# A change to a kernel

A Trainium2 kernel in raw Bass. Each change is traced through the code before it is run; then its result is given, and at the end why.

## The inputs

From the reference program:

~~~python
kernel_name = 'mk_cond_resid_d2_seqx_r4_1a746b'
_drawn_inputs = setup_inputs
def setup_inputs(seed: int=0):
    np.random.seed(seed)
    _w = jnp.asarray
    def _rec_inputs():
        import jax
        import jax.numpy as jnp
        _rk = jax.random.key(seed)
        x = -7.109e-05 + 0.9999 * jax.random.normal(jax.random.fold_in(_rk, 1), (32, 64, 512), jnp.float32)
        _lenS = 64 - jax.random.randint(jax.random.fold_in(_rk, 7), (32,), 0, max(1, 64 // 4) + 1, jnp.int32)
        _lenS2 = 64 - jax.random.randint(jax.random.fold_in(_rk, 8), (32,), 0, max(1, 64 // 4) + 1, jnp.int32)
        itok_B_1_198 = jax.random.randint(jax.random.fold_in(_rk, 11), (32,), 1, 199, jnp.int32)
        itok_B_0_6 = jax.random.randint(jax.random.fold_in(_rk, 12), (32,), 0, 7, jnp.int32)
        return (x, itok_B_1_198, itok_B_0_6)
    x, itok_B_1_198, itok_B_0_6 = _rec_inputs()
    def _L0_cond_setup():
        import jax, jax.numpy as jnp
        import numpy as np
        B, C, T = (128, 64, 512)
        S, D = (200, 64)
        key = jax.random.key(seed)
        k1, k2, k3 = jax.random.split(key, 3)
        x = jax.random.normal(k1, (B, C, T), dtype=jnp.float32)
        conditions = jax.random.randint(k2, (B,), 0, S, dtype=jnp.int64)
        weights = jax.random.normal(k3, (S, C, D), dtype=jnp.float32) / jnp.sqrt(jnp.float32(C))
        return {'x': x, 'conditions': conditions, 'weights': weights}
    _L0_cond_all = _L0_cond_setup()
    _L0_cond_in = {k: v for k, v in _L0_cond_all.items() if k in ('weights',)}
    del _L0_cond_all
    def _L1_cond_setup():
        import jax, jax.numpy as jnp
        import numpy as np
        B, T, D_IN, D_OUT = (16, 512, 512, 512)
        N_ADAPTERS, RANK = (8, 16)
        key = jax.random.key(seed)
        k_x, k_w, k_a, k_b, k_s, k_idx = jax.random.split(key, 6)
        x = jax.random.normal(k_x, (B, T, D_IN), dtype=jnp.float32)
        W = jax.random.normal(k_w, (D_OUT, D_IN), dtype=jnp.float32) * (1.0 / np.sqrt(D_IN))
        A = jax.random.normal(k_a, (N_ADAPTERS, RANK, D_IN), dtype=jnp.float32) * 0.02
        Bm = jax.random.normal(k_b, (N_ADAPTERS, D_OUT, RANK), dtype=jnp.float32) * 0.02
        scalings = jnp.ones((N_ADAPTERS,), dtype=jnp.float32)
        adapter_idx = jax.random.randint(k_idx, (B,), 0, N_ADAPTERS, dtype=jnp.int32)
        return {'x': x, 'W': W, 'A': A, 'Bm': Bm, 'scalings': scalings, 'adapter_idx': adapter_idx}
    _L1_cond_all = _L1_cond_setup()
    _L1_cond_in = {k: v for k, v in _L1_cond_all.items() if k in ('W', 'A', 'Bm', 'scalings')}
    del _L1_cond_all
    return {'x': x, 'itok_B_1_198': itok_B_1_198, 'itok_B_0_6': itok_B_0_6, 'L0_cond_weights': _L0_cond_in['weights'], 'L1_cond_W': _L1_cond_in['W'], 'L1_cond_A': _L1_cond_in['A'], 'L1_cond_Bm': _L1_cond_in['Bm'], 'L1_cond_scalings': _L1_cond_in['scalings']}
def setup_inputs(seed=0):
    import zlib
    import numpy as np
    out = dict(_drawn_inputs(seed))
    spreads = {'L1_cond_scalings': (1.0, 0.2)}
    factors = {}
    for name, (base, spread) in spreads.items():
        noise = np.random.default_rng([zlib.crc32(name.encode()), seed]).standard_normal(out[name].shape)
        drawn = base * np.exp(spread * noise) if base else spread * noise
        out[name] = jnp.asarray(drawn.astype(out[name].dtype))
    for name, factor in factors.items():
        out[name] = (out[name] * factor).astype(out[name].dtype)
    return out
~~~

## The kernel

This version passes the check below.

~~~python
from contextlib import ExitStack
import concourse.bass as bass
from concourse import mybir
def adapted_residual_kernel(nc, xt, heads, w0, head_a, head_b, head_c, head_d, w_late_t, a_t, b_t, out):
    fp32 = mybir.dt.float32
    fp32r = mybir.dt.float32r
    int32 = mybir.dt.int32
    ALU = mybir.AluOpType
    ACT = mybir.ActivationFunctionType
    ds = bass.ds
    EARLY = 3
    P, WIDTH = xt.shape[1:]
    TILES = xt.shape[0] + EARLY
    C = w0.shape[1]
    PER = P // C
    K = WIDTH // P
    ADAPTERS, RANK, OUT = b_t.shape
    AC = PER * RANK
    ROW = AC + OUT + AC
    HALF = (OUT + AC) // 2
    LATE = OUT - HALF
    BANK = 512
    GROUPS = 4
    XBUFS = 3
    BBUFS = 4
    WARM_UP = 8
    READ = 2
    LOW_V, LOW_B, LOW_U = 1, 2, 3
    PLAIN = 2
    AHEAD = 6
    FIRST = (AC, 0)
    A_BANK = (1, 0)
    A_AT = BANK - HALF
    Z_PARTS = (((BANK - HALF, 0, HALF), (0, HALF, OUT - HALF)),
               ((BANK - HALF + AC, 0, HALF - AC), (0, HALF - AC, HALF)))
    BANK_AT = (BANK - HALF, 0)
    HH, HL, LH = 0, 1, 2
    PRODUCTS = [(n, k) for n in (HH, LH, HL) for k in range(K)]
    LOW_X_LAST = [(n, k) for n in (HH, HL, LH) for k in range(K)]
    ROWS = (K - 1, *range(K // 2, K - 1), *range(0, K // 2))
    LOWER, UPPER = (0, K // 2), (K // 2, K)
    HEADS = (head_a, head_b, head_c, head_d)
    HEAD_AT = [sum(h.shape[1] for h in HEADS[:i]) for i in range(len(HEADS) + 1)]
    X_HALF = K // 2 * P
    W_AT = (HEAD_AT[0] + X_HALF, HEAD_AT[2])
    X_AT = ((HEAD_AT[0], HEAD_AT[2] + 2 * HALF), (HEAD_AT[1] + HALF, HEAD_AT[3]),
            (HEAD_AT[3] + X_HALF, HEAD_AT[3] + 2 * X_HALF))
    X1_STEP = X_AT[1][1] - X_AT[1][0]
    PIECES = (((0, HALF), LOWER), ((0, HALF), UPPER), ((HALF, OUT), UPPER), ((HALF, OUT), LOWER))
    DIAGONAL = ((1, 2 * P, HALF), (2, 0, P), (3, P, 2 * P), (1, HALF, 3 * P), (0, 3 * P, 4 * P))
    ADDED = (1, 3, 0, 5)
    BATCHES = ((0, 1), (1, 2)) + tuple((t, t + 2) for t in range(2, TILES, 2))
    BATCH_OF = [next(i for i, (a, b) in enumerate(BATCHES) if a <= t < b) for t in range(TILES)]
    ctx = ExitStack()
    with ctx:
        def sb(name, shape, dt):
            return ctx.enter_context(nc.sbuf_tensor(name, shape, dt))
        def ps(name, shape):
            return ctx.enter_context(nc.psum_tensor(name, shape, fp32))
        def sem(name):
            return ctx.enter_context(nc.semaphore(name))
        index_sb = sb("index_sb", [1, 2 * TILES * PER], int32)
        ident = sb("ident", [P, P], fp32)
        own_rank = sb("own_rank", [P, PER, RANK], fp32)
        group_sb = sb("group_sb", [P, GROUPS], fp32)
        warmed = sb("warmed", [1, 1], fp32)
        head = sb("head", [P, X_AT[1][0] + 2 * X1_STEP], fp32)
        w_late = sb("w_late", [P, K, LATE + AC], fp32)
        moving = sb("moving", [P, 2, K, ROW], fp32r)
        a_scales = sb("a_scales", [P, ADAPTERS * K * RANK + ADAPTERS], fp32)
        a_scaled = sb("a_scaled", [P, ADAPTERS, K * RANK], fp32)
        a_table = sb("a_table", [P, ADAPTERS, 2, K * RANK], fp32r)
        b_raw = sb("b_raw", [P, BBUFS, OUT], fp32)
        b_high = sb("b_high", [P, 2, OUT], fp32r)
        b_stack = sb("b_stack", [P, 2, OUT], fp32r)
        x_raw = sb("x_raw", [P, TILES - EARLY, WIDTH], fp32)
        x_high = sb("x_high", [P, XBUFS, WIDTH], fp32r)
        x_low = sb("x_low", [P, XBUFS, WIDTH], fp32r)
        w0_sb = sb("w0_sb", [P, TILES, P], fp32)
        w0_parts = sb("w0_parts", [P, TILES, 2, P], fp32r)
        low_rank = sb("low_rank", [P, 2, PER, RANK, GROUPS], fp32)
        own_low_rank = sb("own_low_rank", [P, PER, RANK], fp32)
        low_rank_parts = sb("low_rank_parts", [P, 2, PER, RANK, GROUPS], fp32r)
        v_high = sb("v_high", [P, 2, P], fp32r)
        v_rest = sb("v_rest", [P, P], fp32)
        v_stack = sb("v_stack", [P, 2, P], fp32r)
        z_high = sb("z_high", [P, 2, OUT], fp32r)
        z_low = sb("z_low", [P, 2, OUT], fp32r)
        z_plain = sb("z_plain", [P, PLAIN, OUT], fp32)
        out_sb = sb("out_sb", [P, TILES, OUT], fp32)
        z_ps = [ps(f"z_ps{i}", [P, 2, BANK]) for i in range(2)]
        out_ps = [ps(f"out_ps{i}", [P, OUT]) for i in range(2)]
        v_ps = [ps(f"v_ps{i}", [P, BANK]) for i in range(2)]
        index_loaded = sem("index_loaded")
        head_loaded = [sem(f"head_loaded{i}") for i in range(len(HEADS))]
        w_late_loaded = sem("w_late_loaded")
        x_loaded = [head_loaded[3]] + [sem(f"x_loaded{t}") for t in range(EARLY, TILES)]
        a_loaded = sem("a_loaded")
        b_loaded = [sem(f"b_loaded{i}") for i in range(BBUFS)]
        w0_loaded = [sem(f"w0_loaded{i}") for i in range(len(BATCHES))]
        ident_step = sem("ident_step")
        ident_ready = sem("ident_ready")
        own_rank_ready = sem("own_rank_ready")
        w0_preset = sem("w0_preset")
        w_diag = sem("w_diag")
        w_high_ready = sem("w_high_ready")
        w_low_ready = sem("w_low_ready")
        a_scaled_ready = sem("a_scaled_ready")
        a_high_ready = sem("a_high_ready")
        a_ready = sem("a_ready")
        raw_cols_ready = sem("raw_cols_ready")
        a_cols_ready = sem("a_cols_ready")
        b_high_ready = sem("b_high_ready")
        groups_ready = sem("groups_ready")
        b_stack_ready = sem("b_stack_ready")
        x_high_ready = sem("x_high_ready")
        x_low_ready = sem("x_low_ready")
        w0_high_ready = sem("w0_high_ready")
        w0_low_ready = sem("w0_low_ready")
        a_bank_done = sem("a_bank_done")
        w_bank_done = sem("w_bank_done")
        plain_bank_done = [sem(f"plain_bank_done{t}") for t in range(PLAIN)]
        plain_rank_ready = [sem(f"plain_rank_ready{t}") for t in range(PLAIN)]
        low_rank_ready = sem("low_rank_ready")
        rank_high_ready = sem("rank_high_ready")
        rank_parts_ready = sem("rank_parts_ready")
        v_rest_ready = sem("v_rest_ready")
        v_done = sem("v_done")
        v_high_ready = sem("v_high_ready")
        v_ready = sem("v_ready")
        z_plain_ready = [sem(f"z_plain_ready{t}") for t in range(PLAIN)]
        z_high_ready = [sem("z_high_a_ready"), sem("z_high_w_ready")]
        z_low_ready = [sem("z_low_a_ready"), sem("z_low_w_ready")]
        out_done = sem("out_done")
        out_ready = sem("out_ready")
        last_done = sem("last_done")
        last_ready = sem("last_ready")
        stored = sem("stored")
        a_raw = a_scales[:, 0:ADAPTERS * K * RANK].rearrange("p (a n) -> p a n", a=ADAPTERS)
        scale_sb = a_scales[:, ADAPTERS * K * RANK:]
        A_PART, W_PART = 0, 1
        def x_count(t):
            return {2: 1, 1: 2}.get(t, t)
        def x_block(t, k):
            at = X_AT[t][k // (K // 2)] + k % (K // 2) * P
            return head[:, at:at + P]
        def x_of(t):
            if t == 1:
                both = head[:, X_AT[1][0]:X_AT[1][0] + 2 * X1_STEP].rearrange("p (h n) -> p h n", h=2)
                return both[:, :, 0:X_HALF]
            return head[:, X_AT[t][0]:X_AT[t][0] + WIDTH] if t < EARLY else x_raw[:, t - EARLY, :]
        def x_part(parts, t):
            to = parts[:, t % XBUFS, :]
            return to.rearrange("p (h n) -> p h n", h=2) if t == 1 else to
        def w_rows(p):
            (c0, _), (k0, k1) = PIECES[p]
            if c0:
                return w_late[:, k0:k1, 0:LATE]
            return head[:, W_AT[p]:W_AT[p] + 2 * HALF].rearrange("p (k n) -> p k n", k=K // 2)
        def w_block(k, c0, c1):
            if c0 >= HALF:
                return w_late[:, k, c0 - HALF:c1 - HALF]
            at = W_AT[k // (K // 2)] + k % (K // 2) * HALF
            return head[:, at + c0:at + c1]
        block = ctx.enter_context(nc.Block())
        def read_indices(eng, kind, t, count, tiles):
            _, values = nc.values_load_multi_w_load_instructions(
                index_sb[0:1, PER * (TILES * kind + t):PER * (TILES * kind + t + tiles)], engines=(eng.engine,), min_val=0, max_val=count - 1)
            return [values[PER * i:PER * (i + 1)] for i in range(tiles)]
        def side(t):
            return 0 if t < PLAIN else t % 2
        def bank_of(t, part):
            return A_BANK[side(t)] if part == A_PART else 1 - A_BANK[side(t)]
        def z_part(t, part):
            bank = bank_of(t, part)
            at, col, n = Z_PARTS[side(t)][bank]
            return z_ps[t % 2][:, bank, at:at + n], col, n
        @block.sync
        def _(sync):
            def load_x(t):
                sync.dma_start(x_raw[:, t - EARLY, :], xt[t - EARLY]).then_inc(x_loaded[t - 2], 16)
            def load_b(which, t):
                if t >= BBUFS:
                    sync.wait_ge(b_stack_ready, t - BBUFS + 1)
                for s in range(PER):
                    sync.dma_start(b_raw[s * C:(s + 1) * C, t % BBUFS, :],
                                   b_t[ds(which[s], 1), :, :].rearrange("a r (g n) -> (a r) g n", g=1)
                                   .to_broadcast([RANK, GROUPS, OUT]),
                                   ).then_inc(b_loaded[t % BBUFS], 16)
            def store(t):
                sync.wait_ge(out_ready, t + 1)
                sync.dma_start(out[PER * t:PER * (t + 1), :, :].rearrange("s c l -> (s c) l"),
                               out_sb[:, t, :]).then_inc(stored, 16)
            sync.dma_start(index_sb[:], heads.rearrange("(a n) -> a n", a=1)).then_inc(index_loaded, 16)
            sync.dma_start(head[:, HEAD_AT[1]:HEAD_AT[2]], head_b).then_inc(head_loaded[1], 16)
            sync.dma_start(head[:, HEAD_AT[3]:HEAD_AT[4]], head_d).then_inc(head_loaded[3], 16)
            sync.dma_start(w_late[:, :, 0:LATE], w_late_t).then_inc(w_late_loaded, 16)
            sync.wait_ge(index_loaded, 16)
            which = read_indices(sync, 1, 0, ADAPTERS, 2 * READ)
            load_b(which[0], 0)
            load_b(which[1], 1)
            load_x(3)
            load_b(which[2], 2)
            load_x(4)
            load_b(which[3], 3)
            for t in range(4, TILES):
                if t % READ == 0:
                    which = read_indices(sync, 1, t, ADAPTERS, READ)
                if t > 4:
                    load_x(t)
                load_b(which[t % READ], t)
                if t >= AHEAD:
                    store(t - AHEAD)
            for t in range(TILES - AHEAD, TILES - 1):
                store(t)
            last = TILES - 1
            _, col, n = z_part(last, W_PART)
            sync.wait_ge(last_ready, 1)
            sync.dma_start(out[PER * last:, :, col:col + n].rearrange("s c l -> (s c) l"),
                           out_sb[:, last, col:col + n]).then_inc(stored, 16)
        @block.gpsimd
        def _(pool):
            nc.gpsimd.memset(ident[:], 0.0).then_inc(ident_step, 1)
            pool.wait_ge(ident_step, 1)
            nc.gpsimd.affine_select(out=ident[:], in_=ident[:], compare_op=ALU.not_equal, fill=1.0,
                                    base=0, pattern=[[-1, P]], channel_multiplier=1).then_inc(ident_ready, 1)
            def take_a(which, t):
                at = 0 if t % 2 and t > 1 else AC + OUT
                if t == 2:
                    pool.wait_ge(plain_bank_done[1], 1)
                if t >= PLAIN + 2:
                    pool.wait_ge(a_bank_done, t - 1 - PLAIN)
                for s in range(PER):
                    dst = moving[:, :, :, at + s * RANK:at + (s + 1) * RANK].rearrange("p h k r -> p (h k) r")
                    src = a_table[:, ds(which[s], 1), :, :].rearrange("p a h (k r) -> p (a h k) r", k=K)
                    nc.gpsimd.tensor_copy(dst, src.bitcast(fp32)).then_inc(a_cols_ready, 1)
            def add_w0(which, t):
                for s in range(PER):
                    pool.dma_start(w0_sb[s * C:(s + 1) * C, t, s * C:(s + 1) * C],
                                   w0[ds(which[s], 1), :, :].rearrange("a c d -> (a c) d"),
                                   accum_op=ALU.add).then_inc(w0_loaded[BATCH_OF[t]], 16)
            pool.wait_ge(index_loaded, 16)
            rows = read_indices(pool, 0, 0, w0.shape[0], 2 * READ)
            pool.wait_ge(w0_preset, 2)
            add_w0(rows[0], 0)
            add_w0(rows[1], 1)
            which = read_indices(pool, 1, 1, ADAPTERS, READ + 1)
            pool.wait_ge(a_ready, 1)
            take_a(which[0], 1)
            add_w0(rows[2], 2)
            add_w0(rows[3], 3)
            take_a(which[1], 2)
            take_a(which[2], 3)
            for t in range(4, TILES):
                if t % READ == 0:
                    rows = read_indices(pool, 0, t, w0.shape[0], READ)
                    which = read_indices(pool, 1, t, ADAPTERS, READ)
                    add_w0(rows[0], t)
                    if t + 1 < TILES:
                        add_w0(rows[1], t + 1)
                take_a(which[t % READ], t)
        @block.scalar
        def _(act):
            act.dma_start(head[:, HEAD_AT[0]:HEAD_AT[1]], head_a).then_inc(head_loaded[0], 16)
            act.dma_start(head[:, HEAD_AT[2]:HEAD_AT[3]], head_c).then_inc(head_loaded[2], 16)
            act.dma_start(a_scales[:], a_t).then_inc(a_loaded, 16)
            nc.scalar.activation(warmed[:], nc.const_aps.tensor(1.0, [1, 1], fp32), ACT.Copy)
            act.wait_ge(index_loaded, 16)
            first = read_indices(act, 1, 0, ADAPTERS, 1)
            def high_of_w(p):
                (c0, c1), (k0, k1) = PIECES[p]
                if p < 2:
                    act.wait_ge(head_loaded[0], 16)
                    act.wait_ge(head_loaded[p + 1], 16)
                else:
                    act.wait_ge(w_late_loaded, 16)
                if ADDED[p]:
                    act.wait_ge(w_diag, ADDED[p])
                nc.scalar.activation(moving[:, 0, k0:k1, AC + c0:AC + c1], w_rows(p),
                                     ACT.Copy).then_inc(w_high_ready, 1)
            def take_raw_a(t):
                at = LATE
                for s in range(PER):
                    dst = w_late[:, :, at + s * RANK:at + (s + 1) * RANK]
                    src = a_raw[:, ds(first[t][s], 1), :].rearrange("p a (k r) -> p (a k) r", k=K)
                    nc.scalar.activation(dst, src, ACT.Copy,
                                         scale=scale_sb[:, ds(first[t][s], 1)]).then_inc(raw_cols_ready, 1)
            def high_of_z(t, part):
                z, col, n = z_part(t, part)
                if part == A_PART:
                    act.wait_ge(low_rank_ready, t - PLAIN + 1)
                else:
                    act.wait_ge(w_bank_done, t + 1)
                if t >= PLAIN + 2:
                    act.wait_ge(out_done, t - 1)
                nc.scalar.activation(z_high[:, t % 2, col:col + n], z, ACT.Copy).then_inc(z_high_ready[part], 1)
            def take_z(t, part):
                z, col, n = z_part(t, part)
                if part == A_PART:
                    act.wait_ge(plain_rank_ready[t], 1)
                else:
                    act.wait_ge(w_bank_done, t + 1)
                nc.scalar.activation(z_plain[:, t, col:col + n], z, ACT.Copy).then_inc(z_plain_ready[t], 1)
            def high_of_b(t):
                act.wait_ge(b_loaded[t % BBUFS], 16 * PER * (t // BBUFS + 1))
                if t >= 2:
                    act.wait_ge(b_stack_ready, t - 1)
                nc.scalar.activation(b_high[:, t % 2, :], b_raw[:, t % BBUFS, :], ACT.Copy,
                                     scale=group_sb[:, LOW_B:LOW_B + 1]).then_inc(b_high_ready, 1)
            def high_of_x(t):
                if t == 1:
                    act.wait_ge(head_loaded[1], 16)
                    act.wait_ge(head_loaded[3], 16)
                else:
                    act.wait_ge(x_loaded[t - 2], 16)
                if t >= PLAIN + XBUFS:
                    act.wait_ge(w_bank_done, t - XBUFS + 1)
                nc.scalar.activation(x_part(x_high, t), x_of(t), ACT.Copy).then_inc(x_high_ready, 1)
            def high_of_v(t):
                act.wait_ge(v_done, t + 1)
                if t >= 2:
                    act.wait_ge(v_ready, t - 1)
                nc.scalar.activation(v_high[:, t % 2, :], v_ps[t % 2][:, 0:P], ACT.Copy,
                                     scale=group_sb[:, LOW_V:LOW_V + 1]).then_inc(v_high_ready, 1)
            def high_of_w0(i):
                first, end = BATCHES[i]
                act.wait_ge(w0_loaded[i], 16 * PER * (end - first))
                nc.scalar.activation(w0_parts[:, first:end, 0, :], w0_sb[:, first:end, :],
                                     ACT.Copy).then_inc(w0_high_ready, 1)
            def high_of_low_rank(t):
                act.wait_ge(low_rank_ready, t - PLAIN + 1)
                if t >= PLAIN + 2:
                    act.wait_ge(v_done, t - 1)
                each = own_low_rank[:].rearrange("p s (r g) -> p s r g", g=1).to_broadcast([P, PER, RANK, LOW_U])
                nc.scalar.activation(low_rank_parts[:, t % 2, :, :, 0:LOW_U], each, ACT.Copy).then_inc(rank_high_ready, 1)
            def take_out(t):
                act.wait_ge(out_done, t + 1)
                nc.scalar.activation(out_sb[:, t, :], out_ps[t % 2][:], ACT.Copy).then_inc(out_ready, 1)
            high_of_w(0)
            high_of_w(1)
            high_of_x(2)
            take_z(0, W_PART)
            act.wait_ge(a_loaded, 16)
            take_raw_a(0)
            take_z(1, W_PART)
            act.wait_ge(a_scaled_ready, 1)
            nc.scalar.activation(a_table[:, :, 0, :], a_scaled[:], ACT.Copy).then_inc(a_high_ready, 1)
            high_of_w(2)
            high_of_w(3)
            high_of_x(1)
            take_z(0, A_PART)
            high_of_z(2, W_PART)
            high_of_v(0)
            act.wait_ge(groups_ready, 2)
            high_of_b(0)
            high_of_x(3)
            high_of_b(1)
            take_z(1, A_PART)
            high_of_w0(BATCH_OF[2])
            high_of_v(1)
            take_out(0)
            high_of_low_rank(2)
            high_of_z(2, A_PART)
            high_of_x(4)
            high_of_v(2)
            high_of_b(2)
            take_out(1)
            last = TILES - 1
            for t in range(3, last):
                if t > 3:
                    high_of_z(t - 1, W_PART)
                if t + 2 < TILES:
                    high_of_x(t + 2)
                high_of_low_rank(t)
                high_of_z(t, A_PART)
                high_of_b(t)
                high_of_v(t)
                take_out(t - 1)
                if t % 2:
                    high_of_w0(BATCH_OF[t + 1])
            high_of_z(last - 1, W_PART)
            high_of_b(last)
            high_of_low_rank(last)
            high_of_z(last, A_PART)
            high_of_v(last)
            high_of_z(last, W_PART)
            take_out(last - 1)
            _, col, n = z_part(last, A_PART)
            act.wait_ge(out_done, last + 1)
            nc.scalar.activation(out_sb[:, last, col:col + n], out_ps[last % 2][:, 0:n],
                                 ACT.Copy).then_inc(out_ready, 1)
            act.wait_ge(out_ready, TILES)
            act.dma_start(out[PER * last:, :, col:col + n].rearrange("s c l -> (s c) l"),
                          out_sb[:, last, col:col + n]).then_inc(stored, 16)
            act.wait_ge(stored, 16 * (TILES + 1))
        @block.vector
        def _(dve):
            def add_diagonal(i):
                k, c0, c1 = DIAGONAL[i]
                if c0 >= HALF:
                    dve.wait_ge(w_late_loaded, 16)
                else:
                    dve.wait_ge(head_loaded[(0, 1, 2, 2)[k]], 16)
                diag = w_block(k, c0, c1)
                nc.vector.tensor_tensor(out=diag, in0=diag, in1=ident[:, c0 - ROWS[k] * P:c1 - ROWS[k] * P],
                                        op=ALU.add).then_inc(w_diag, 1)
            def low_of_x(t):
                dve.wait_ge(x_high_ready, x_count(t))
                nc.vector.tensor_tensor(out=x_part(x_low, t), in0=x_of(t),
                                        in1=x_part(x_high, t).bitcast(fp32),
                                        op=ALU.subtract).then_inc(x_low_ready, 1)
            def low_of_w(p):
                (c0, c1), (k0, k1) = PIECES[p]
                dve.wait_ge(w_high_ready, p + 1)
                nc.vector.tensor_tensor(out=moving[:, 1, k0:k1, AC + c0:AC + c1], in0=w_rows(p),
                                        in1=moving[:, 0, k0:k1, AC + c0:AC + c1].bitcast(fp32),
                                        op=ALU.subtract).then_inc(w_low_ready, 1)
            def low_of_w0(i):
                first, end = BATCHES[i]
                dve.wait_ge(w0_high_ready, i - BATCH_OF[PLAIN] + 1)
                nc.vector.tensor_tensor(out=w0_parts[:, first:end, 1, :], in0=w0_sb[:, first:end, :],
                                        in1=w0_parts[:, first:end, 0, :].bitcast(fp32),
                                        op=ALU.subtract).then_inc(w0_low_ready, 1)
            def low_of_z(t, part):
                z, col, n = z_part(t, part)
                dve.wait_ge(z_high_ready[part], t - PLAIN + 1)
                if t >= PLAIN + 2:
                    dve.wait_ge(out_done, t - 1)
                nc.vector.tensor_tensor(out=z_low[:, t % 2, col:col + n], in0=z,
                                        in1=z_high[:, t % 2, col:col + n].bitcast(fp32),
                                        op=ALU.subtract).then_inc(z_low_ready[part], 1)
            def low_of_b(t):
                dve.wait_ge(b_high_ready, t + 1)
                if t >= 2:
                    dve.wait_ge(out_done, t - 1)
                nc.vector.tensor_tensor(out=b_stack[:, t % 2, :], in0=b_raw[:, t % BBUFS, :],
                                        in1=b_high[:, t % 2, :].bitcast(fp32),
                                        op=ALU.subtract).then_inc(b_stack_ready, 1)
            def take_low_rank(t):
                if t < PLAIN:
                    dve.wait_ge(plain_bank_done[t], 1)
                else:
                    dve.wait_ge(a_bank_done, t - PLAIN + 1)
                if t >= PLAIN + 1:
                    dve.wait_ge(rank_parts_ready, t - PLAIN)
                u = z_ps[t % 2][:, A_BANK[side(t)], A_AT:A_AT + AC]
                if t < PLAIN:
                    each = u.rearrange("p (s r g) -> p s r g", s=PER, g=1).to_broadcast([P, PER, RANK, LOW_U])
                    own = own_rank[:].rearrange("p s (r g) -> p s r g", g=1).to_broadcast([P, PER, RANK, LOW_U])
                    nc.vector.tensor_tensor(out=low_rank[:, t, :, :, 0:LOW_U], in0=each, in1=own,
                                            op=ALU.mult).then_inc(plain_rank_ready[t], 1)
                else:
                    nc.vector.tensor_tensor(out=own_low_rank[:], in0=u.rearrange("p (s r) -> p s r", s=PER),
                                            in1=own_rank[:], op=ALU.mult).then_inc(low_rank_ready, 1)
            def low_of_low_rank(t):
                dve.wait_ge(rank_high_ready, t - PLAIN + 1)
                nc.vector.tensor_tensor(out=low_rank_parts[:, t % 2, :, :, LOW_U], in0=own_low_rank[:],
                                        in1=low_rank_parts[:, t % 2, :, :, 0].bitcast(fp32),
                                        op=ALU.subtract).then_inc(rank_parts_ready, 1)
            def low_of_v(t):
                dve.wait_ge(v_high_ready, t + 1)
                if t >= 2:
                    dve.wait_ge(out_done, t - 1)
                dst = v_stack[:, t % 2, :] if t < PLAIN else v_rest[:]
                nc.vector.tensor_tensor(out=dst, in0=v_ps[t % 2][:, 0:P], in1=v_high[:, t % 2, :].bitcast(fp32),
                                        op=ALU.subtract).then_inc(v_ready if t < PLAIN else v_rest_ready, 1)
                if t >= PLAIN:
                    dve.wait_ge(v_rest_ready, t - PLAIN + 1)
                    nc.vector.scalar_tensor_tensor(out=v_stack[:, t % 2, :], in0=v_ps[t % 2][:, P:2 * P],
                                                   scalar=group_sb[:, LOW_V:LOW_V + 1], in1=v_rest[:],
                                                   op0=ALU.mult, op1=ALU.add).then_inc(v_ready, 1)
            nc.vector.memset(own_rank[:], 0.0).then_inc(own_rank_ready, 1)
            nc.vector.memset(low_rank[:], 0.0).then_inc(own_rank_ready, 1)
            dve.wait_ge(own_rank_ready, 2)
            for s in range(PER):
                nc.vector.memset(own_rank[s * C:(s + 1) * C, s, :], 1.0).then_inc(own_rank_ready, 1)
            dve.wait_ge(ident_ready, 1)
            for g in (LOW_B, LOW_V):
                rows = ident[:].rearrange("p (a r g) -> p g a r", g=GROUPS, r=RANK)[:, g, :, :]
                nc.vector.tensor_reduce(out=group_sb[:, g:g + 1], in_=rows, axis=mybir.AxisListType.XY,
                                        op=ALU.add).then_inc(groups_ready, 1)
            for first, end in ((0, 2 * READ), (2 * READ, TILES)):
                every = ident[:].rearrange("p (a q) -> p a q", a=1).to_broadcast([P, end - first, P])
                nc.vector.tensor_copy(w0_sb[:, first:end, :], every).then_inc(w0_preset, 1)
            add_diagonal(0)
            add_diagonal(1)
            add_diagonal(2)
            low_of_w(0)
            low_of_w(1)
            low_of_x(2)
            dve.wait_ge(a_loaded, 16)
            every = scale_sb.rearrange("p (a q) -> p a q", q=1).to_broadcast([P, ADAPTERS, K * RANK])
            nc.vector.tensor_tensor(out=a_scaled[:], in0=a_raw, in1=every, op=ALU.mult).then_inc(a_scaled_ready, 1)
            add_diagonal(3)
            add_diagonal(4)
            dve.wait_ge(a_high_ready, 1)
            nc.vector.tensor_tensor(out=a_table[:, :, 1, :], in0=a_scaled[:],
                                    in1=a_table[:, :, 0, :].bitcast(fp32),
                                    op=ALU.subtract).then_inc(a_ready, 1)
            low_of_w(2)
            dve.wait_ge(own_rank_ready, 2 + PER)
            take_low_rank(0)
            low_of_w(3)
            low_of_x(1)
            low_of_v(0)
            low_of_z(2, W_PART)
            low_of_b(0)
            take_low_rank(1)
            low_of_x(3)
            low_of_b(1)
            low_of_v(1)
            low_of_w0(BATCH_OF[2])
            take_low_rank(2)
            low_of_low_rank(2)
            low_of_z(2, A_PART)
            low_of_x(4)
            low_of_v(2)
            low_of_b(2)
            last = TILES - 1
            for t in range(3, last):
                if t > 3:
                    low_of_z(t - 1, W_PART)
                take_low_rank(t)
                low_of_low_rank(t)
                low_of_z(t, A_PART)
                if t + 2 < TILES:
                    low_of_x(t + 2)
                low_of_b(t)
                low_of_v(t)
                if t % 2:
                    low_of_w0(BATCH_OF[t + 1])
            low_of_z(last - 1, W_PART)
            take_low_rank(last)
            low_of_low_rank(last)
            low_of_z(last, A_PART)
            low_of_b(last)
            low_of_v(last)
            low_of_z(last, W_PART)
            _, col, n = z_part(last, W_PART)
            dve.wait_ge(last_done, 1)
            nc.vector.tensor_copy(out_sb[:, last, col:col + n], v_ps[(last + 1) % 2][:, 0:n]).then_inc(last_ready, 1)
        @block.tensor
        def _(pe):
            def z_bank(t, part):
                bank = bank_of(t, part)
                return z_ps[t % 2][:, bank, BANK_AT[bank]:BANK_AT[bank] + HALF]
            def plain_products(t, part, ks):
                for n, k in ks:
                    w = w_late[:, k, :] if part == A_PART else w_block(k, 0, HALF)
                    last = nc.tensor.matmul(z_bank(t, part), x_block(t, k), w, start=(n == 0), stop=(n == K - 1))
                return last
            def products(t, part, which):
                at = FIRST[side(t)] + bank_of(t, part) * HALF
                for n, k in which:
                    x = x_low if n == LH else x_high
                    if t < PLAIN and (n, k) == (HL, 0):
                        pe.wait_ge(w_low_ready, len(PIECES))
                    if (n, k) == (HH, 0):
                        pe.wait_ge(x_high_ready, x_count(t))
                    if (n, k) == (LH, 0):
                        pe.wait_ge(x_low_ready, x_count(t))
                    last = nc.tensor.matmul(z_bank(t, part), x[:, t % XBUFS, k * P:(k + 1) * P],
                                            moving[:, int(n == HL), k, at:at + HALF],
                                            start=((n, k) == which[0] if t < PLAIN else (n, k) == PRODUCTS[0]),
                                            stop=((n, k) == which[-1] if t < PLAIN else (n, k) == PRODUCTS[-1]))
                return last
            def a_bank(t):
                pe.wait_ge(a_cols_ready, PER * t)
                if t - 2 < PLAIN:
                    pe.wait_ge(z_plain_ready[t - 2], 2)
                else:
                    pe.wait_ge(z_low_ready[A_PART], t - 1 - PLAIN)
                products(t, A_PART, PRODUCTS).then_inc(a_bank_done, 1)
            def w_bank(t, first, end):
                if first == 0 and t - 2 >= PLAIN:
                    pe.wait_ge(z_low_ready[W_PART], t - 1 - PLAIN)
                last = products(t, W_PART, PRODUCTS[first:end])
                if end == len(PRODUCTS):
                    last.then_inc(w_bank_done, 1)
            def weigh_low_rank(t):
                if t < PLAIN:
                    pe.wait_ge(plain_rank_ready[t], 1)
                    pe.wait_ge(w0_loaded[BATCH_OF[t]], 16 * PER)
                else:
                    pe.wait_ge(rank_parts_ready, t - PLAIN + 1)
                    pe.wait_ge(w0_low_ready, BATCH_OF[t] - BATCH_OF[PLAIN] + 1)
                if t >= 2:
                    pe.wait_ge(v_ready, t - 1)
                if t < PLAIN:
                    nc.tensor.matmul(v_ps[t][:, 0:P], low_rank[:, t].rearrange("p s r g -> p (s r g)"),
                                     w0_sb[:, t, :], start=True, stop=True).then_inc(v_done, 1)
                else:
                    nc.tensor.matmul(v_ps[t % 2][:, 0:2 * P],
                                     low_rank_parts[:, t % 2].rearrange("p s r g -> p (s r g)"),
                                     w0_parts[:, t].rearrange("p h n -> p (h n)"),
                                     start=True, stop=True).then_inc(v_done, 1)
            def add_low_rank(t, dst, col, n, stop):
                pe.wait_ge(v_ready, t + 1)
                pe.wait_ge(b_stack_ready, t + 1)
                return nc.tensor.matmul(dst, v_stack[:, t % 2, :], b_stack[:, t % 2, col:col + n],
                                        start=False, stop=stop)
            def plain_layer0(t):
                pe.wait_ge(w0_loaded[BATCH_OF[t]], 16 * PER)
                pe.wait_ge(z_plain_ready[t], 2)
                nc.tensor.matmul(out_ps[t % 2][:], w0_sb[:, t, :], z_plain[:, t, :], start=True, stop=False)
                add_low_rank(t, out_ps[t % 2][:], 0, OUT, True).then_inc(out_done, 1)
            def layer0(t, dst, col, n, parts):
                pe.wait_ge(w0_low_ready, BATCH_OF[t] - BATCH_OF[PLAIN] + 1)
                for part in parts:
                    pe.wait_ge(z_high_ready[part], t - PLAIN + 1)
                nc.tensor.matmul(dst, w0_parts[:, t, 0, :], z_high[:, t % 2, col:col + n], start=True, stop=False)
                nc.tensor.matmul(dst, w0_parts[:, t, 1, :], z_high[:, t % 2, col:col + n], start=False, stop=False)
                add_low_rank(t, dst, col, n, False)
                for part in parts:
                    pe.wait_ge(z_low_ready[part], t - PLAIN + 1)
                return nc.tensor.matmul(dst, w0_parts[:, t, 0, :], z_low[:, t % 2, col:col + n], start=False, stop=True)
            def whole_layer0(t):
                pe.wait_ge(out_ready, t - 1)
                layer0(t, out_ps[t % 2][:], 0, OUT, (A_PART, W_PART)).then_inc(out_done, 1)
            ones = nc.const_aps.tensor(1.0, [P, P], fp32)
            for _ in range(WARM_UP):
                nc.tensor.matmul(v_ps[1][:, 0:P], ones, ones, start=True, stop=True)
            in_turn = list(enumerate(range(K)))
            without_diagonal_first = list(enumerate((*range(K // 2, K), *reversed(range(K // 2)))))
            pe.wait_ge(head_loaded[0], 16)
            plain_products(0, W_PART, in_turn[:1])
            pe.wait_ge(head_loaded[1], 16)
            plain_products(1, W_PART, in_turn[:1])
            pe.wait_ge(w_diag, 1)
            plain_products(0, W_PART, in_turn[1:2])
            plain_products(1, W_PART, in_turn[1:2])
            pe.wait_ge(w_diag, 2)
            plain_products(0, W_PART, in_turn[2:3])
            pe.wait_ge(w_diag, 3)
            plain_products(0, W_PART, in_turn[3:]).then_inc(w_bank_done, 1)
            pe.wait_ge(head_loaded[3], 16)
            plain_products(1, W_PART, in_turn[2:]).then_inc(w_bank_done, 1)
            pe.wait_ge(z_plain_ready[0], 1)
            pe.wait_ge(w_high_ready, 2)
            w_bank(2, 0, K)
            pe.wait_ge(raw_cols_ready, PER)
            pe.wait_ge(w_late_loaded, 16)
            plain_products(0, A_PART, without_diagonal_first[:2])
            pe.wait_ge(w_diag, 4)
            plain_products(0, A_PART, without_diagonal_first[2:3])
            pe.wait_ge(w_diag, 5)
            plain_products(0, A_PART, without_diagonal_first[3:]).then_inc(plain_bank_done[0], 1)
            w_bank(2, K, 2 * K)
            pe.wait_ge(w_low_ready, 2)
            w_bank(2, 2 * K, 3 * K)
            weigh_low_rank(0)
            pe.wait_ge(w_high_ready, len(PIECES))
            pe.wait_ge(a_cols_ready, PER)
            products(1, A_PART, LOW_X_LAST).then_inc(plain_bank_done[1], 1)
            plain_layer0(0)
            weigh_low_rank(1)
            a_bank(2)
            plain_layer0(1)
            weigh_low_rank(2)
            last = TILES - 1
            for t in range(3, last):
                a_bank(t)
                w_bank(t, 0, 2 * K)
                whole_layer0(t - 1)
                weigh_low_rank(t)
                w_bank(t, 2 * K, 3 * K)
            a_bank(last)
            w_bank(last, 0, 2 * K)
            weigh_low_rank(last)
            w_bank(last, 2 * K, 3 * K)
            whole_layer0(last - 1)
            pe.wait_ge(out_ready, last - 1)
            _, col, n = z_part(last, A_PART)
            layer0(last, out_ps[last % 2][:, 0:n], col, n, (A_PART,)).then_inc(out_done, 1)
            pe.wait_ge(v_ready, last)
            _, col, n = z_part(last, W_PART)
            layer0(last, v_ps[(last + 1) % 2][:, 0:n], col, n, (W_PART,)).then_inc(last_done, 1)
def kernel(x, itok_B_1_198, itok_B_0_6, L0_cond_weights, L1_cond_W, L1_cond_A, L1_cond_Bm, L1_cond_scalings):
    import numpy as np
    import concourse.bacc as bacc
    from concourse import mybir as mb
    from concourse.bass_utils import run_bass_kernel_spmd
    n_adapters, rank, d_in = L1_cond_A.shape
    samples, c, _ = x.shape
    P = 128
    K = d_in // P
    per = P // c
    rows = [K - 1, *range(K // 2, K - 1), *range(0, K // 2)]
    out_w = np.asarray(L1_cond_W).shape[0]
    half = (out_w + per * rank) // 2
    xs = np.asarray(x).reshape(samples // per, P, K, P).transpose(0, 3, 2, 1)[:, :, rows, :]
    ws = np.asarray(L1_cond_W).T.reshape(K, P, out_w)[rows].transpose(1, 0, 2)
    def side_by_side(*parts):
        return np.concatenate([a.reshape(P, -1) for a in parts], axis=1)
    low, high = slice(0, K // 2), slice(K // 2, K)
    arrays = {
        "xt": xs[3:].reshape(samples // per - 3, P, d_in),
        "heads": np.concatenate([np.asarray(itok_B_1_198), np.asarray(itok_B_0_6)]),
        "w0": np.asarray(L0_cond_weights),
        "head_a": side_by_side(xs[0][:, low], ws[:, 0, :half]),
        "head_b": side_by_side(ws[:, 1, :half], xs[1][:, low]),
        "head_c": side_by_side(ws[:, high, :half], xs[0][:, high]),
        "head_d": side_by_side(xs[1][:, high], xs[2]),
        "w_late_t": ws[:, :, half:],
        "a_t": np.concatenate([
            np.asarray(L1_cond_A).reshape(n_adapters, rank, K, P)[:, :, rows].transpose(3, 0, 2, 1).reshape(
                P, n_adapters * K * rank),
            np.broadcast_to(np.asarray(L1_cond_scalings), (P, n_adapters))], axis=1),
        "b_t": np.asarray(L1_cond_Bm).transpose(0, 2, 1),
    }
    arrays = {name: np.ascontiguousarray(a) for name, a in arrays.items()}
    out_shape = np.asarray(x).shape
    nc = bacc.Bacc("TRN2", target_bir_lowering=False, num_devices=1)
    args = [nc.dram_tensor(name, a.shape, mb.dt.from_np(a.dtype), kind="ExternalInput").ap()
            for name, a in arrays.items()]
    args.append(nc.dram_tensor("out", out_shape, mb.dt.float32, kind="ExternalOutput").ap())
    adapted_residual_kernel(nc, *args)
    result = run_bass_kernel_spmd(nc, [arrays], core_ids=[0])
    return result.results[0]["out"]
~~~

## The check

Each version is built for the chip and then run in the instruction-level simulator with its race detector on. The run must end, and the outputs must be finite and agree with the reference within bounds. A version can fail by a data race, a semaphore race, a deadlock, NaN or inf, wrong values, a read of memory that it has not written, or a refusal by the build. The simulator fills memory that was never written with NaN and refuses most reads of bytes that still belong to an earlier tile.

## Change 1, to the kernel above

~~~diff
--- before.py
+++ after.py
@@ -23,7 +23,7 @@
     GROUPS = 4
     XBUFS = 3
     BBUFS = 4
-    WARM_UP = 8
+    WARM_UP = 7
     READ = 2
     LOW_V, LOW_B, LOW_U = 1, 2, 3
     PLAIN = 2
@@ -34,6 +34,7 @@
     Z_PARTS = (((BANK - HALF, 0, HALF), (0, HALF, OUT - HALF)),
                ((BANK - HALF + AC, 0, HALF - AC), (0, HALF - AC, HALF)))
     BANK_AT = (BANK - HALF, 0)
+    RAW_A = (AC + LATE, AC + LATE)
     HH, HL, LH = 0, 1, 2
     PRODUCTS = [(n, k) for n in (HH, LH, HL) for k in range(K)]
     LOW_X_LAST = [(n, k) for n in (HH, HL, LH) for k in range(K)]
@@ -65,7 +66,7 @@
         group_sb = sb("group_sb", [P, GROUPS], fp32)
         warmed = sb("warmed", [1, 1], fp32)
         head = sb("head", [P, X_AT[1][0] + 2 * X1_STEP], fp32)
-        w_late = sb("w_late", [P, K, LATE + AC], fp32)
+        w_late = sb("w_late", [P, K, AC + LATE + AC], fp32)
         moving = sb("moving", [P, 2, K, ROW], fp32r)
         a_scales = sb("a_scales", [P, ADAPTERS * K * RANK + ADAPTERS], fp32)
         a_scaled = sb("a_scaled", [P, ADAPTERS, K * RANK], fp32)
@@ -155,11 +156,11 @@
         def w_rows(p):
             (c0, _), (k0, k1) = PIECES[p]
             if c0:
-                return w_late[:, k0:k1, 0:LATE]
+                return w_late[:, k0:k1, AC:AC + LATE]
             return head[:, W_AT[p]:W_AT[p] + 2 * HALF].rearrange("p (k n) -> p k n", k=K // 2)
         def w_block(k, c0, c1):
             if c0 >= HALF:
-                return w_late[:, k, c0 - HALF:c1 - HALF]
+                return w_late[:, k, AC + c0 - HALF:AC + c1 - HALF]
             at = W_AT[k // (K // 2)] + k % (K // 2) * HALF
             return head[:, at + c0:at + c1]
         block = ctx.enter_context(nc.Block())
@@ -171,9 +172,14 @@
             return 0 if t < PLAIN else t % 2
         def bank_of(t, part):
             return A_BANK[side(t)] if part == A_PART else 1 - A_BANK[side(t)]
+        BORROWED = (PLAIN, W_PART)
         def z_part(t, part):
+            if (t, part) == BORROWED:
+                return out_ps[1][:, 0:HALF], 0, HALF
             bank = bank_of(t, part)
             at, col, n = Z_PARTS[side(t)][bank]
+            if t < PLAIN and part == A_PART and RAW_A[t] == 0:
+                at += AC
             return z_ps[t % 2][:, bank, at:at + n], col, n
         @block.sync
         def _(sync):
@@ -194,7 +200,8 @@
             sync.dma_start(index_sb[:], heads.rearrange("(a n) -> a n", a=1)).then_inc(index_loaded, 16)
             sync.dma_start(head[:, HEAD_AT[1]:HEAD_AT[2]], head_b).then_inc(head_loaded[1], 16)
             sync.dma_start(head[:, HEAD_AT[3]:HEAD_AT[4]], head_d).then_inc(head_loaded[3], 16)
-            sync.dma_start(w_late[:, :, 0:LATE], w_late_t).then_inc(w_late_loaded, 16)
+            sync.dma_start(a_scales[:], a_t).then_inc(a_loaded, 16)
+            sync.dma_start(w_late[:, :, AC:AC + LATE], w_late_t).then_inc(w_late_loaded, 16)
             sync.wait_ge(index_loaded, 16)
             which = read_indices(sync, 1, 0, ADAPTERS, 2 * READ)
             load_b(which[0], 0)
@@ -247,10 +254,10 @@
             which = read_indices(pool, 1, 1, ADAPTERS, READ + 1)
             pool.wait_ge(a_ready, 1)
             take_a(which[0], 1)
+            take_a(which[2], 3)
             add_w0(rows[2], 2)
             add_w0(rows[3], 3)
             take_a(which[1], 2)
-            take_a(which[2], 3)
             for t in range(4, TILES):
                 if t % READ == 0:
                     rows = read_indices(pool, 0, t, w0.shape[0], READ)
@@ -263,7 +270,6 @@
         def _(act):
             act.dma_start(head[:, HEAD_AT[0]:HEAD_AT[1]], head_a).then_inc(head_loaded[0], 16)
             act.dma_start(head[:, HEAD_AT[2]:HEAD_AT[3]], head_c).then_inc(head_loaded[2], 16)
-            act.dma_start(a_scales[:], a_t).then_inc(a_loaded, 16)
             nc.scalar.activation(warmed[:], nc.const_aps.tensor(1.0, [1, 1], fp32), ACT.Copy)
             act.wait_ge(index_loaded, 16)
             first = read_indices(act, 1, 0, ADAPTERS, 1)
@@ -279,7 +285,7 @@
                 nc.scalar.activation(moving[:, 0, k0:k1, AC + c0:AC + c1], w_rows(p),
                                      ACT.Copy).then_inc(w_high_ready, 1)
             def take_raw_a(t):
-                at = LATE
+                at = RAW_A[t]
                 for s in range(PER):
                     dst = w_late[:, :, at + s * RANK:at + (s + 1) * RANK]
                     src = a_raw[:, ds(first[t][s], 1), :].rearrange("p a (k r) -> p (a k) r", k=K)
@@ -339,9 +345,9 @@
             high_of_w(0)
             high_of_w(1)
             high_of_x(2)
-            take_z(0, W_PART)
             act.wait_ge(a_loaded, 16)
             take_raw_a(0)
+            take_z(0, W_PART)
             take_z(1, W_PART)
             act.wait_ge(a_scaled_ready, 1)
             nc.scalar.activation(a_table[:, :, 0, :], a_scaled[:], ACT.Copy).then_inc(a_high_ready, 1)
@@ -356,9 +362,9 @@
             high_of_x(3)
             high_of_b(1)
             take_z(1, A_PART)
+            take_out(0)
+            high_of_v(1)
             high_of_w0(BATCH_OF[2])
-            high_of_v(1)
-            take_out(0)
             high_of_low_rank(2)
             high_of_z(2, A_PART)
             high_of_x(4)
@@ -443,7 +449,8 @@
                     dve.wait_ge(a_bank_done, t - PLAIN + 1)
                 if t >= PLAIN + 1:
                     dve.wait_ge(rank_parts_ready, t - PLAIN)
-                u = z_ps[t % 2][:, A_BANK[side(t)], A_AT:A_AT + AC]
+                at = 0 if t < PLAIN and RAW_A[t] == 0 else A_AT
+                u = z_ps[t % 2][:, A_BANK[side(t)], at:at + AC]
                 if t < PLAIN:
                     each = u.rearrange("p (s r g) -> p s r g", s=PER, g=1).to_broadcast([P, PER, RANK, LOW_U])
                     own = own_rank[:].rearrange("p s (r g) -> p s r g", g=1).to_broadcast([P, PER, RANK, LOW_U])
@@ -503,8 +510,8 @@
             low_of_w(3)
             low_of_x(1)
             low_of_v(0)
+            low_of_b(0)
             low_of_z(2, W_PART)
-            low_of_b(0)
             take_low_rank(1)
             low_of_x(3)
             low_of_b(1)
@@ -542,11 +549,14 @@
         @block.tensor
         def _(pe):
             def z_bank(t, part):
+                if (t, part) == BORROWED:
+                    return out_ps[1][:, 0:HALF]
                 bank = bank_of(t, part)
                 return z_ps[t % 2][:, bank, BANK_AT[bank]:BANK_AT[bank] + HALF]
             def plain_products(t, part, ks):
                 for n, k in ks:
-                    w = w_late[:, k, :] if part == A_PART else w_block(k, 0, HALF)
+                    at = min(RAW_A[t], AC)
+                    w = w_late[:, k, at:at + LATE + AC] if part == A_PART else w_block(k, 0, HALF)
                     last = nc.tensor.matmul(z_bank(t, part), x_block(t, k), w, start=(n == 0), stop=(n == K - 1))
                 return last
             def products(t, part, which):
@@ -564,13 +574,13 @@
                                             start=((n, k) == which[0] if t < PLAIN else (n, k) == PRODUCTS[0]),
                                             stop=((n, k) == which[-1] if t < PLAIN else (n, k) == PRODUCTS[-1]))
                 return last
-            def a_bank(t):
-                pe.wait_ge(a_cols_ready, PER * t)
+            def a_bank(t, first):
+                pe.wait_ge(a_cols_ready, PER * max(t, 3))
                 if t - 2 < PLAIN:
                     pe.wait_ge(z_plain_ready[t - 2], 2)
                 else:
                     pe.wait_ge(z_low_ready[A_PART], t - 1 - PLAIN)
-                products(t, A_PART, PRODUCTS).then_inc(a_bank_done, 1)
+                products(t, A_PART, PRODUCTS[first:]).then_inc(a_bank_done, 1)
             def w_bank(t, first, end):
                 if first == 0 and t - 2 >= PLAIN:
                     pe.wait_ge(z_low_ready[W_PART], t - 1 - PLAIN)
@@ -602,7 +612,10 @@
             def plain_layer0(t):
                 pe.wait_ge(w0_loaded[BATCH_OF[t]], 16 * PER)
                 pe.wait_ge(z_plain_ready[t], 2)
+                if t % 2:
+                    pe.wait_ge(z_low_ready[W_PART], 1)
                 nc.tensor.matmul(out_ps[t % 2][:], w0_sb[:, t, :], z_plain[:, t, :], start=True, stop=False)
+            def plain_low_rank(t):
                 add_low_rank(t, out_ps[t % 2][:], 0, OUT, True).then_inc(out_done, 1)
             def layer0(t, dst, col, n, parts):
                 pe.wait_ge(w0_low_ready, BATCH_OF[t] - BATCH_OF[PLAIN] + 1)
@@ -635,9 +648,8 @@
             plain_products(0, W_PART, in_turn[3:]).then_inc(w_bank_done, 1)
             pe.wait_ge(head_loaded[3], 16)
             plain_products(1, W_PART, in_turn[2:]).then_inc(w_bank_done, 1)
-            pe.wait_ge(z_plain_ready[0], 1)
             pe.wait_ge(w_high_ready, 2)
-            w_bank(2, 0, K)
+            w_bank(2, 0, 2 * K)
             pe.wait_ge(raw_cols_ready, PER)
             pe.wait_ge(w_late_loaded, 16)
             plain_products(0, A_PART, without_diagonal_first[:2])
@@ -645,26 +657,30 @@
             plain_products(0, A_PART, without_diagonal_first[2:3])
             pe.wait_ge(w_diag, 5)
             plain_products(0, A_PART, without_diagonal_first[3:]).then_inc(plain_bank_done[0], 1)
-            w_bank(2, K, 2 * K)
             pe.wait_ge(w_low_ready, 2)
             w_bank(2, 2 * K, 3 * K)
             weigh_low_rank(0)
+            plain_layer0(0)
             pe.wait_ge(w_high_ready, len(PIECES))
             pe.wait_ge(a_cols_ready, PER)
             products(1, A_PART, LOW_X_LAST).then_inc(plain_bank_done[1], 1)
-            plain_layer0(0)
+            pe.wait_ge(a_cols_ready, 2 * PER)
+            pe.wait_ge(z_plain_ready[1], 1)
+            products(3, A_PART, PRODUCTS[:K])
+            plain_low_rank(0)
             weigh_low_rank(1)
-            a_bank(2)
+            a_bank(2, 0)
             plain_layer0(1)
+            plain_low_rank(1)
             weigh_low_rank(2)
             last = TILES - 1
             for t in range(3, last):
-                a_bank(t)
+                a_bank(t, K if t == 3 else 0)
                 w_bank(t, 0, 2 * K)
                 whole_layer0(t - 1)
                 weigh_low_rank(t)
                 w_bank(t, 2 * K, 3 * K)
-            a_bank(last)
+            a_bank(last, 0)
             w_bank(last, 0, 2 * K)
             weigh_low_rank(last)
             w_bank(last, 2 * K, 3 * K)
~~~

### Trace

1. The diff, in order.
 - `WARM_UP` 8 to 7: warm-up matmuls into `v_ps[1]`.
 - `RAW_A = (AC + LATE, AC + LATE)`, and `w_late` widened with W moved to `AC:AC + LATE` in the DMA, `w_rows` and `w_block`.
 - `BORROWED`: part (2, W) goes to `out_ps[1][:, 0:HALF]`, in `z_part` and `z_bank`.
 - The `a_t` load moves from the scalar to the sync queue.
 - Pool: `take_a` for tile 3 goes ahead of tile 2.
 - Scalar: `take_raw_a(0)` before `take_z(0, W_PART)`; `take_out(0)`, `high_of_v(1)`, `high_of_w0` reordered.
 - Vector: a conditional `at` in `take_low_rank`; `low_of_b(0)` before `low_of_z(2, W_PART)`.
 - Tensor: `a_bank(t, first)` with a new wait count, `plain_layer0` split, a wait on `z_low_ready[W_PART]`, one wait on `z_plain_ready[0]` removed, tile 3's A products issued early in part.

2. Constants: P=128, K=4, PER=2, RANK=16, AC=32, OUT=512, ROW=576, HALF=272, LATE=240, TILES=16. `RAW_A` is (272, 272). `w_late` has 304 columns: 0..31 unwritten, 32..271 from the DMA, 272..303 from `take_raw_a`. Does any reader touch 0..31? `plain_products` uses `at = min(272, 32)` = 32, so it reads 32..303. `w_rows` reads 32..271. `add_diagonal(3)` reaches 32..143 of k=1 and `add_diagonal(4)` 144..271 of k=0. The unwritten columns have no reader. Growth is 512 bytes per partition, too small to need a sum.

3. Both `RAW_A[t] == 0` branches are false, so `z_part(0, A_PART)` stays at bank 1, 0..239, and u stays at 240..271. Those are the columns where W and then raw A land. The layout agrees.

4. Borrowed bank. `products(2, W_PART, ...)` reads `moving` at 32+0*272 = 32..303, giving output columns 0..271; `z_part` returns column 0, count 272. These match. Who else uses `out_ps[1]`? The first is `plain_layer0(1)`, with `start=True`. It now waits `z_low_ready[W_PART]` >= 1, raised by `low_of_z(2, W_PART)`, which itself waits for `z_high_ready[W_PART]` >= 1. Scalar and vector reads are thus both over, one after the other, before the overwrite. The bank × quadrant collision rule of the Trainium skill's PSUM page is respected.

5. The removed `pe.wait_ge(z_plain_ready[0], 1)` guarded `z_ps[0]` bank 0 against tile 2's W part. The next writer of that bank is now tile 4's W part. Before it, `a_bank(2)` waits `z_plain_ready[0]` >= 2, which covers `take_z(0, W_PART)`. Tile 0's A products use bank 1, a different bank from the one `take_z(0, W_PART)` may be reading.

6. Early tile 3. `bank_of(3, A_PART)` = 0, so the HH products write `z_ps[1]` bank 0, last holding (1, W). Does `z_plain_ready[1]` >= 1 mean the W read? Scalar issues `take_z(1, W_PART)` far ahead of `take_z(1, A_PART)`, and the skill's PSUM page gives ScalarE a strict FIFO. The first increment is the W read. Meanwhile `take_low_rank(1)` and `take_z(1, A_PART)` read bank 1, not bank 0.

7. Operands of that call: `moving[:, 0, k, 0:272]`. A columns 0..31 come from `take_a` at=0 for tile 3; pool counts are tile 1 -> 2, tile 3 -> 4, tile 2 -> 6. The wait is 4. W columns are under `w_high_ready` >= 4. `x_high` slot 0 is under `x_high_ready` >= 3, from order 2, 1, 3. Does the earlier write of columns 0..31 hit a reader? Tile 2 W reads 32..303 and tile 1 A reads 304..575, so no.

8. `take_a` of tile 2 writes 544..575 behind `plain_bank_done[1]`, after tile 1's products. `a_bank(2, 0)` waits 2*max(2,3) = 6. `a_bank(3, K)` also waits 6 and runs `PRODUCTS[4:]`; `start` holds only for `PRODUCTS[0]`, in the early call, and `stop` only for the last. No intervening matmul writes `z_ps[1]` bank 0, so the partial sum survives. `take_a` for 4 waits `a_bank_done` 1 and for 5 waits 2, which `a_bank(3, K)` raises at its end.

9. `plain_layer0(0)` opens a group in `out_ps[0]`, closed by `plain_low_rank(0)`. Between them the targets are `z_ps[1]` banks 1 and 0 only. `out_done` still rises once per tile, at the group's end.

10. Deadlock search on the new order.
 - Tensor at `plain_layer0(0)` needs `z_plain_ready[0]` = 2. Scalar reaches `take_z(0, A_PART)` after W and x pieces whose waits are DMA, `w_diag`, `w_bank_done` 1 and 2, and `a_scaled_ready`. Vector reaches `take_low_rank(0)` after `low_of_w(2)`. All are met earlier.
 - Early tile 3 needs `high_of_x(3)`, behind `high_of_z(2, W_PART)` (`w_bank_done` 3, already issued), `high_of_v(0)` (`v_done` 1, already issued) and `high_of_b(0)`. Pool reaches tile 3's `take_a` with only `a_ready` behind it.
 - `plain_low_rank(0)` needs `v_ready` 1 and `b_stack_ready` 1; vector gives both before `take_low_rank(1)`.
 - `take_out(0)` needs `out_done` 1, raised before `weigh_low_rank(1)`; then `high_of_v(1)` gets `v_done` 2 and vector's `low_of_v(1)` feeds `plain_low_rank(1)`.
 - `weigh_low_rank(2)` needs `w0_low_ready` 1 and `rank_parts_ready` 1, both from work depending only on `a_bank(2, 0)` and DMAs. No cycle appears.

11. Slot reuse: `high_of_x(4)` and `low_of_x(4)` take slot 1 after `high_of_z(2, A_PART)` and `low_of_z(2, A_PART)`, hence after `a_bank_done` 1, which follows tile 1's products. `high_of_x(5)` takes slot 2 after the same point; `high_of_x(6)` takes slot 0 behind `w_bank_done` 4, after both parts of tile 3.

12. `a_t` on the sync queue keeps its own semaphore `a_loaded`; scalar and vector still wait 16. `take_raw_a(0)` writes columns 272..303, disjoint from the W DMA, and tensor waits `raw_cols_ready` 2. In the loop, t=8 and the final `a_bank(last, 0)` start at product 0, with their old waits.

13. Weighing: no fault on any schedule traced. The riskiest new access is the loan of `out_ps[1]`, closed by `pe.wait_ge(z_low_ready[W_PART], 1)`; next is the early tile 3 group, closed by `pe.wait_ge(z_plain_ready[1], 1)` and the a_cols count of 4. The forecast is a pass.

Verdict before the run: it passes the check (chance of passing: 92 in 100).

### Result

The version passed the check.

## Why change 1 passed

A near version failed with a data race:

~~~text
PsumBankConflict: PSUM bank conflict (core 0): DVE READ(z_ps1) and the earlier PE WRITE(z_ps1) both use PSUM bank 3, partitions 0-31, and nothing orders them: the earlier instruction is PE instruction #49 and engine DVE is only synchronized with PE instructions through #45.
Prior Instruction I-2345 :  PE Matmult out=[dt.float32@z_ps1_set+512:[[1024, 128], [1, 272]]] in=[dt.float32r@moving_set+1424:[[4608, 128], [1, 272]], dt.float32r@x_high_set+256:[[1536, 128], [1, 128]]] start_tensor_calc=False stop_tensor_calc=False tile_size=(128, 128) tile_position=(0, 0) 
[cut]
~~~

From that version to this one (the hunks that bear on the fault; 3 others are left out):

~~~diff
--- before.py
+++ after.py
@@ -665,9 +665,10 @@
             pe.wait_ge(a_cols_ready, PER)
             products(1, A_PART, LOW_X_LAST).then_inc(plain_bank_done[1], 1)
+            pe.wait_ge(a_cols_ready, 2 * PER)
+            pe.wait_ge(z_plain_ready[1], 1)
+            products(3, A_PART, PRODUCTS[:K])
             plain_low_rank(0)
-            pe.wait_ge(z_plain_ready[1], 1)
-            w_bank(3, 0, K)
             weigh_low_rank(1)
-            a_bank(2)
+            a_bank(2, 0)
             plain_layer0(1)
             plain_low_rank(1)
@@ -675,10 +676,10 @@
             last = TILES - 1
             for t in range(3, last):
-                a_bank(t)
-                w_bank(t, K if t == 3 else 0, 2 * K)
+                a_bank(t, K if t == 3 else 0)
+                w_bank(t, 0, 2 * K)
                 whole_layer0(t - 1)
                 weigh_low_rank(t)
                 w_bank(t, 2 * K, 3 * K)
-            a_bank(last)
+            a_bank(last, 0)
             w_bank(last, 0, 2 * K)
             weigh_low_rank(last)
~~~

The weakest place is the early tile 3 group in `z_ps[1]`. `z_plain_ready[1]` >= 1 proves only that `take_z(1, W_PART)` has read bank 0. Bank 1 still holds tile 1's A part, which `take_low_rank(1)` and `take_z(1, A_PART)` read.

This version issues `products(3, A_PART, PRODUCTS[:K])`. `bank_of(3, A_PART)` is 0, the bank that wait frees. Tile 3's W part goes to bank 1 only after `weigh_low_rank(1)` has waited for `plain_rank_ready[1]` and `a_bank(3, K)` for `z_plain_ready[1]` >= 2.

The near version used the same wait for `w_bank(3, 0, K)`. Its message shows a PE write at `z_ps1_set+512`, so bank 1. `moving_set+1424` is 2*576 + 272, and `x_high_set+256` is slot 0, k=2: tile 3's third HH product. The DVE read is likely `take_low_rank(1)`. Its `plain_bank_done[1]` orders it after tile 1's products, likely PE #45; the low-rank add and three products then reach #49. `plain_low_rank(0)` needs only `low_of_v(0)` and `low_of_b(0)`, both ahead of that read.

The rule is in the message and on the Trainium skill's PSUM page: two engines on one bank and quadrant must be ordered.

The trace in hindsight. Step 6 decided it: it put tile 3's A part in bank 0 and the unfinished tile 1 readers in bank 1.

Step 10 has two false statements. "with only `a_ready` behind it": Pool also waits for `ident_step`, `index_loaded` and `w0_preset` 2. "depending only on `a_bank(2, 0)` and DMAs": on both the scalar and vector queues that work also sits behind tile 1's V step, which needs `v_done` 2 from `weigh_low_rank(1)`, and on scalar behind `take_out(0)`, which needs `out_done` 1. Tensor issues both producers before `a_bank(2, 0)`, so no cycle follows.

The pass settles the doubts about the loan of `out_ps[1]` and deadlock for the simulator; a chip was not run.

To carry over. When matmuls are hoisted over a shared PSUM tensor, work out which bank they write and check that the wait count covers every engine's last read of that bank, not just the first increment of the semaphore.
